# A change to a kernel

A Trainium2 kernel in raw Bass. Each change is traced through the code before it is run; then its result is given, and at the end why.

## The inputs

The reference program's inputs, by name, type and shape:

~~~text
x: float32 [16, 56, 128]
ctx_1024: float32 [16, 1500, 128]
L0_attn_Wqk_t: float32 [128, 128]
L0_attn_Wv_t: float32 [128, 128]
L0_attn_Wo_t: float32 [128, 128]
L0_attn_tau_t: float32 [16, 1, 1]
L0_attn_Wqk_c: float32 [128, 128]
L0_attn_Wv_c: float32 [128, 128]
L0_attn_Wo_c: float32 [128, 128]
L0_attn_tau_c: float32 [8, 1, 1]
L0_attn_ln1_w: float32 [128]
L0_attn_ln1_b: float32 [128]
L0_attn_ln2_w: float32 [128]
L0_attn_ln2_b: float32 [128]
L0_attn_gamma1: float32 [128]
L0_attn_gamma2: float32 [128]
L0_xattn_wq: float32 [128, 128]
L0_xattn_bq: float32 [128]
L0_xattn_wk: float32 [128, 128]
L0_xattn_bk: float32 [128]
L0_xattn_wv: float32 [128, 128]
L0_xattn_bv: float32 [128]
L0_xattn_wo: float32 [128, 128]
L0_xattn_bo: float32 [128]
L0_ffn_gate_w: float32 [8, 128]
L0_ffn_wg: float32 [8, 512, 128]
L0_ffn_wu: float32 [8, 512, 128]
L0_ffn_wd: float32 [8, 128, 512]
~~~

## The kernel

This version passes the check below. Parts that the changes do not touch are left out, as marked.

~~~python
from contextlib import ExitStack
import numpy as np
import concourse.bass as bass
from concourse import mybir
F32 = mybir.dt.float32
F32R = mybir.dt.float32r
ALU = mybir.AluOpType
ACT = mybir.ActivationFunctionType
AX = mybir.AxisListType
B, N, D, S = 16, 56, 128, 1500
H, DH = 16, 8
CH, CD = 8, 16
E, I = 8, 512
EPS = 1e-5
PAIRS = B // 2
PITCH = 64
HQ = H * N
HALF = HQ // 2
# ... lines 19 to 21 left out
QT7 = HQ // 128
IT = I // 128
TT = B * N // 128
GH = 4
GROUPS = H // GH
SHIFT_ROW = 3 * GH * DH
# ... lines 28 to 33 left out
        self.engine, self.sem, self.n = engine, sem, 0
# ... lines 35 to 40 left out
        self.engine = engine
        return self
def shape_constants():
    row = np.arange(128)
    ident = np.eye(128)
    head = (row[:, None] // DH == np.arange(H)[None, :]) * 1.0
    den = (row[:, None] == 32 * (row[None, :] // 32) + 16) * 1.0
    quarter = (row[:, None] // DH % 4 == np.arange(4)[None, :]) * 1.0
    block = np.where(row[:, None] // CD == row[None, :] // CD, 0.0, OFF_BLOCK)
    before = np.broadcast_to((np.arange(E)[None, :] < np.arange(E)[:, None]) * 1.0, (128, E, E)).reshape(128, -1)
    parts = {"ident": ident, "den": den, "block": block,
             "ones": np.ones((128, 128)), "head": head, "quarter": quarter, "before": before}
# ... lines 53 to 57 left out
    return np.concatenate(lots, axis=1), at
def build(nc, x_in, ctx_in, mats_in, rows_in, cols_in, gate_in, consts_in, const_at, wgu_in, wd_in, out):
    ctx = ExitStack()
    with ctx:
# ... lines 62 to 65 left out
        PS = ctx.enter_context(nc.psum_tensor("PS", [128, 8, 512], F32))
        X = sb("X", [128, PAIRS, D])
# ... lines 68 to 75 left out
        C = {n: consts[:, a:a + w] for n, (a, w) in const_at.items()}
# ... lines 77 to 81 left out
        Tb = T[:, :].rearrange("p (b n) -> p b n", n=PITCH)
# ... lines 83 to 90 left out
        def layernorm(dve, step, number, src, dst, ready):
# ... lines 92 to 99 left out
            for p in range(PAIRS):
                last = nc.vector.tensor_scalar(dst[:, p, :], src[:, p, :], moments[:, p, 0:1], rstd[:, p:p + 1],
                                               ALU.subtract, ALU.mult)
# ... lines 103 to 116 left out
        def exists(n, count):
            return not isinstance(n, int) or n < count
        def later(n, first):
            return not isinstance(n, int) or n >= first
# ... lines 121 to 125 left out
        values = sb("values", [KR, 2, KT, H // 2, 32])
# ... lines 127 to 135 left out
        STACK_DMAS = 3 * GROUPS
# ... lines 137 to 140 left out
        def load_ctx(sp, b, j):
            sp.dma_start(ctxT[:, j, :], ctx_in[bass.ds(b, 1), :, :].rearrange("a p k -> p (a k)")
                         ).then_inc(ctx_loaded[j], 16)
        def project_keys(pe, b, j, u, c, bank=MISC):
# ... lines 145 to 148 left out
        def project_values(pe, b, j, u, c, bank=MISC):
# ... lines 150 to 161 left out
        def read_keys(act, b, j, u, c, bank=MISC):
            if later(b, 1):
                act.wait_ge(k_lo_ready, KC * (b - 1) + c + 1)
            act.wait_ge(k_projected, KC * b + c + 1)
            k = slice(KW * c, KW * c + KW)
            if c == 0 and later(b, 2):
# ... lines 168 to 171 left out
        def split_keys(pool, b, j, u):
            if later(b, 2):
                pool.wait_ge(stack_loaded[j], 16 * STACK_DMAS * u)
            for c in range(KC):
                pool.wait_ge(k_ready, KC * b + c + 1)
                k = slice(KW * c, KW * c + KW)
                nc.gpsimd.tensor_tensor(k_lo[:, j, k], k_full[:, k], k_hi[:, j, k].bitcast(F32), ALU.subtract
                                        ).then_inc(k_lo_ready, 1)
        def read_values(dve, b, j, c, bank=MISC):
            dve.wait_ge(v_projected, KC * b + c + 1)
            if c == 0 and later(b, 2):
                dve.wait_ge(pv_done, KT * (b - 1))
            nc.vector.tensor_tensor(
                values[:, j, 4 * c:4 * c + 4, :, 0:2 * DH],
# ... lines 186 to 191 stand in the diff
        with s1:
            Z = sb1("Z", [128, PAIRS, D])
            Y = sb1("Y", [128, PAIRS, D])
            qkT = sb1("qkT", [128, PAIRS * 128])
            v_all = sb1("v_all", [N, B, D])
            coef = sb1("coef", [128, 3])
            scaled = sb1("scaled", [128, PAIRS * 128])
# ... lines 199 to 206 stand in the diff
            probsT = sb1("probsT", [N, 2, H, 128])
            heads_out = sb1("heads_out", [128, 2, 2, 4 * PITCH])
            wo_quarter = sb1("wo_quarter", [128, 4, D])
            wo_scaled = sb1("wo_scaled", [128, 2, D])
            gram_left = sb1("gram_left", [128, B, D])
            gram_right = sb1("gram_right", [128, B, D])
            gram = sb1("gram", [128, B, D])
            gmin = sb1("gmin", [128, B])
            gsum = sb1("gsum", [128, B])
# ... lines 216 to 226 left out
            qk_copied = sem("qk_copied")
            v_copied = sem("v_copied")
            blocks_dve = sem("blocks_dve")
            blocks_pool = sem("blocks_pool")
            logits_done = sem("logits_done")
            max_done = sem("max_done")
            shifted_ready = sem("shifted_ready")
# ... lines 234 to 253 left out
            mixed = sem("mixed")
            mixed_copied = sem("mixed_copied")
            outc_done = sem("outc_done")
            x1_ready = sem("x1_ready")
            HEADS = PS[:, 6, :]
# ... lines 259 to 270 stand in the diff
                    sp.dma_start(X[:, :, :], x_in).then_inc(x_loaded, 16)
                    sp.dma_start(consts[:, :], consts_in).then_inc(consts_loaded, 16)
                    sp.dma_start(cols[:, :], cols_in).then_inc(consts_loaded, 16)
                    sp.dma_start(rows[:, :, :], rows_in).then_inc(consts_loaded, 16)
                    sp.dma_start(mats[:, :, :], mats_in).then_inc(weights_loaded, 16)
# ... lines 276 to 279 left out
                def _(pool):
                    nc.gpsimd.memset(minus_half[:, :], -0.5).then_inc(eps_added, 1)
                    layernorm_power(pool, 0)
                    layernorm_power(pool, 1)
                    pool.wait_ge(consts_loaded, 48)
                    pool.wait_ge(scaled_ready, 1)
# ... lines 286 to 297 stand in the diff
                    def turn(p, j, u):
                        if exists(p + 3, PAIRS):
                            blocks(p + 3, 1 - j)
                    pipelined(pool, turn, PAIRS)
# ... lines 302 to 307 left out
                def _(act):
# ... lines 309 to 317 left out
                    def copy_qk(p, j):
                        if later(p, 2):
                            act.wait_ge(logits_done, p - 1)
                        nc.scalar.copy(qk_pair[:, j, :], qkT[:, bass.ts(p, 128)]).then_inc(qk_copied, 1)
                    def copy_v(p, j):
                        nc.scalar.copy(v_pair[:, j, :, :], v_all[:, bass.ts(p, 2), :]).then_inc(v_copied, 1)
                    def exp(p, j):
                        act.wait_ge(shifted_ready, p + 1)
                        nc.scalar.activation(probs[:, j, :], probs[:, j, :], ACT.Exp).then_inc(exp_ready, 1)
# ... lines 327 to 330 left out
                        nc.scalar.copy(v_all[:, 4 * c:4 * c + 4, :],
                                       PS[0:N, 4 + c, :].rearrange("p (b d) -> p b d", b=4)).then_inc(v_all_ready, 1)
                    act.wait_ge(v_all_ready, 4)
                    copy_v(0, 0)
                    copy_v(1, 1)
                    exp(0, 0)
                    def turn(p, j, u):
                        if exists(p + 2, PAIRS):
                            copy_qk(p + 2, j)
                        for a in range(2):
                            for c in range(2):
                                act.wait_ge(turned, 4 * p + 2 * a + c + 1)
                                h0 = 8 * a + 4 * c
                                last = nc.scalar.copy(probsT[:, j, h0:h0 + 4, :],
                                                      PS[0:N, 4 + c, :].rearrange("p (h n) -> p h n", h=4))
                            last.then_inc(turned_copied[a], 1)
                            if a == 0 and exists(p + 1, PAIRS):
                                exp(p + 1, 1 - j)
                        act.wait_ge(pv1_done, p + 1)
                        nc.scalar.copy(heads_out[:, j, :, :], HEADS.rearrange("p (e n) -> p e n", e=2)
                                       ).then_inc(pv1_copied, 1)
                        if exists(p + 2, PAIRS):
                            copy_v(p + 2, j)
                    pipelined(act, turn, PAIRS)
                    for c in range(KC):
                        read_keys(act, 0, 0, 0, c)
                    for c in range(2):
                        act.wait_ge(y_turned, c + 3)
                        once = PS[:, c, :].rearrange("p (b n) -> p b n", n=PITCH).unsqueeze(2)
                        nc.scalar.activation(T2[:, 8 * c:8 * c + 8, :, :], once.broadcast_to([128, B // 2, 2, PITCH]),
                                             ACT.Identity, bias=COL["ln2_b"], scale=COL["ln2_w"]).then_inc(y_copied, 1)
                    for c in range(4):
                        act.wait_ge(qkc_projected, c + 1)
                        r = slice(PITCH, 2 * PITCH)
# ... lines 365 to 382 left out
                def _(dve):
# ... lines 384 to 386 left out
                    layernorm(dve, step, 0, X, Z, z_ready)
# ... lines 388 to 390 left out
                    nc.vector.tensor_scalar(coef[:, 0:1], COL["tau_t"], 2.0 / DH ** 0.5, None, ALU.mult)
                    nc.vector.tensor_scalar(coef[:, 1:2], COL["tau_t"], -1.0 / DH ** 0.5, None, ALU.mult)
                    nc.vector.tensor_scalar(coef[:, 2:3], COL["tau_c"], -2.0 / N ** 0.5, None, ALU.mult
                                            ).then_inc(coef_ready, 1)
                    dve.wait_ge(coef_ready, 1)
                    dve.wait_ge(qk_read, 2)
                    nc.vector.tensor_scalar(scaled[:, :], qkT[:, :], coef[:, 0:1], None, ALU.mult)
# ... lines 398 to 425 stand in the diff
                        nc.vector.tensor_reduce(out=row_sum[:, j, :], in_=tile, axis=AX.X, op=ALU.add).then_inc(sum_done, 1)
                        dve.wait_ge(sum_done, p + 1)
                        nc.vector.reciprocal(row_sum[:, j, :], row_sum[:, j, :]).then_inc(inverse_done, 1)
                        dve.wait_ge(inverse_done, p + 1)
# ... lines 430 to 437 stand in the diff
                            step.mark(nc.vector.tensor_tensor(wo_scaled[:, 1, :], MAT["Wo_c"], ROW["gamma2"], ALU.mult))
                            step.wait()
                            for k in range(4):
                                last = nc.vector.tensor_scalar(wo_quarter[:, k, :], wo_scaled[:, 0, :],
                                                               C["quarter"][:, k:k + 1], None, ALU.mult)
                            last.then_inc(wo_ready, 1)
                    shift(0, 0)
                    normalise(0, 0)
                    def add_heads(p):
                        dve.wait_ge(out1_done, p + 1)
                        nc.vector.tensor_tensor(Z[:, bass.ds(p, 1), :], Z[:, bass.ds(p, 1), :], OUT1.unsqueeze(1), ALU.add
                                                ).then_inc(out1_added, 1)
# ... lines 450 to 457 stand in the diff
                            normalise(p + 1, 1 - j)
                    pipelined(dve, turn, PAIRS)
                    add_heads(PAIRS - 1)
                    dve.wait_ge(out1_added, PAIRS)
                    layernorm(dve, step, 2, Z, Y, y_ready)
                    step.mark(nc.vector.tensor_tensor(X[:, :, :], X[:, :, :], Z[:, :, :], ALU.add))
                    dve.wait_ge(left_filled, 1)
                    step.mark(nc.vector.memset(gram_left[PITCH // 2:PITCH, :, :], 0.0))
                    step.wait()
                    for c in range(4):
                        dve.wait_ge(qkc_projected, c + 1)
                        for side, r in ((gram_right, PITCH), (gram_left, N)):
# ... lines 470 to 472 left out
                    mask = C["block"].unsqueeze(1).broadcast_to([128, 8, D])
                    for c in range(2):
                        part = gram[:, 8 * c:8 * c + 8, :]
                        dve.wait_ge(gram_done, c + 1)
                        step.mark(nc.vector.scalar_tensor_tensor(
                            part, PS[:, 2 * c:2 * c + 2, :].rearrange("p a (b d) -> p (a b) d", b=4), coef[:, 2:3], mask,
                            ALU.mult, ALU.add))
                        step.wait()
                        nc.vector.tensor_reduce(out=gmin[:, 8 * c:8 * c + 8], in_=part, axis=AX.X, op=ALU.min
                                                ).then_inc(gram_shift, 1)
                    for c in range(2):
# ... lines 484 to 487 left out
                        nc.vector.tensor_tensor(part, part, total.unsqueeze(2).broadcast_to([128, 8, D]), ALU.mult
# ... lines 489 to 492 left out
                    for c in range(2):
                        dve.wait_ge(outc_done, c + 1)
                        nc.vector.tensor_tensor(X[:, 4 * c:4 * c + 4, :], X[:, 4 * c:4 * c + 4, :],
# ... lines 496 to 500 left out
                def _(pe):
                    def turn_tokens(number):
                        for c in range(2):
                            pe.wait_ge(y_ready, 2 * number + c + 1)
                            for p in range(4):
                                last = nc.tensor.transpose(PS[:, c, 128 * p:128 * p + 128], Y[:, 4 * c + p, :], C["ident"])
# ... lines 507 to 511 left out
                        pe.wait_ge(y_copied, c + 1)
                        nc.tensor.matmul(PS[:, 2 + c, :], MAT["Wqk_t"], T[:, c * 512:(c + 1) * 512], start=True, stop=True
                                         ).then_inc(qk_projected, 1)
                    for b in range(B):
                        mm = nc.tensor.matmul(PS[0:N, 4 + b // 4, 128 * (b % 4):128 * (b % 4) + 128], Tb[:, b, 0:N],
# ... lines 517 to 540 stand in the diff
                                                       probs[:, j, (8 * a + h) * N:(8 * a + h + 1) * N], C["ident"])
                            if h % 4 == 3:
                                last.then_inc(turned, 1)
                    def attend(p, j):
                        pe.wait_ge(v_all_ready, 4)
                        pe.wait_ge(v_copied, p + 1)
                        pe.wait_ge(turned_copied[1], p + 1)
                        for e in range(2):
                            for k in range(4):
                                last = nc.tensor.matmul(
                                    PS[32 * k:32 * k + 32, 6, 256 * e:256 * e + 256], v_pair[:, j, e, 32 * k:32 * k + 32],
                                    probsT[:, j, 4 * k:4 * k + 4, PITCH * e:PITCH * e + PITCH], start=True, stop=True)
                        last.then_inc(pv1_done, 1)
                    def project_heads(p, j):
                        pe.wait_ge(pv1_copied, p + 1)
                        if later(p, 1):
                            pe.wait_ge(out1_added, p)
                        if not isinstance(p, int) or p + 1 < PAIRS:
                            pe.wait_ge(probs_ready, p + 2)
                        for k in range(4):
                            for e in range(2):
                                last = nc.tensor.matmul(PS[PITCH * e:PITCH * e + PITCH, 7, 0:D],
                                                        heads_out[:, j, e, PITCH * k:PITCH * k + PITCH], wo_quarter[:, k, :],
# ... lines 564 to 572 stand in the diff
                    def turn(p, j, u):
                        if later(p, 1):
# ... lines 575 to 590 stand in the diff
                    first_keys(pe, 0)
                    turn_tokens(1)
                    pe.wait_ge(y_copied, 4)
                    for b in range(B):
                        twice = T2[:, b, :, :].rearrange("p a n -> p (a n)")
# ... lines 596 to 600 left out
                    for c in range(2):
                        nc.tensor.matmul(PS[:, 6 + c, :], MAT["Wv_c"], T2[:, 8 * c:8 * c + 8, 0, :], start=True, stop=True
                                         ).then_inc(vc_projected, 1)
                    for b in range(B):
# ... lines 605 to 607 left out
                        r = slice(0, PITCH + N)
# ... lines 609 to 623 left out
                    for c in range(2):
                        for p in range(4 * c, 4 * c + 4):
                            for e in range(2):
                                last = nc.tensor.matmul(
                                    PS[PITCH * e:PITCH * e + PITCH, 4 + c, 128 * (p % 4):128 * (p % 4) + 128],
                                    qkT[:, 128 * p + PITCH * e:128 * p + PITCH * e + PITCH], gram[:, 2 * p + e, :],
# ... lines 630 to 637 left out
        def load_gate_up(sp, e, j):
            sp.dma_start(w_gate_up[:, j, :], wgu_in[bass.ds(e, 1), :, :].rearrange("a p n -> p (a n)")
                         ).then_inc(gate_up_loaded[j], 16)
        def load_down(sp, e, j):
            sp.dma_start(w_down[:, j, :, :], wd_in[bass.ds(e, 1), :, :, :].rearrange("a p t n -> p (a t) n")
# ... lines 643 to 646 left out
        with s2:
# ... lines 648 to 653 left out
            HALF_TILES = [slice(0, -(-HALF // 128)), slice(-(-HALF // 128), QT7)]
# ... lines 655 to 683 left out
            def max_bank(b, n):
                return BANK_OF["max", n] if later(b, 1) else (n + 4) % 6
            def turn_bank(b, a):
                return bank("turn", a) if later(b, 1) else MISC
            q_all = sb2("q_all", [128, B * PITCH])
            Y2 = q_all[:, :].rearrange("p (a d) -> p a d", a=PAIRS)
            q_hi = sb2("q_hi", [128, B * PITCH], F32R)
            k_stack = sb2("k_stack", [SHIFT_ROW + 1, 2, GROUPS, S], F32R)
            q_block_hi = sb2("q_block_hi", [128, 2, HQ], F32R)
            q_copies = sb2("q_copies", [SHIFT_ROW, GROUPS, B, N], F32R)
            q_stack = sb2("q_stack", [128, 2, HQ], F32R)
            chunk_max = sb2("chunk_max", [128, QT7, KC])
            P = sb2("P", [KR, RING, HQ])
# ... lines 697 to 726 left out
            with nc.Block() as block:
                @block.sync
                def _(sp):
                    def load_stack(b, j):
# ... lines 731 to 734 left out
                        for q, part in enumerate((k_hi, k_lo, k_hi)):
                            for g in range(GROUPS):
                                sp.dma_start(k_stack[32 * q:32 * q + 32, j, g, :].bitcast(F32),
                                             part[32 * g:32 * g + 32, j, :].bitcast(F32)).then_inc(stack_loaded[j], 16)
                    def load_copies():
                        sp.wait_ge(q_split, 2)
                        for q, part in enumerate((q_hi[:, :].bitcast(F32), q_hi[:, :].bitcast(F32), q_all[:, :])):
                            for g in range(GROUPS):
                                sp.dma_start(q_copies[32 * q:32 * q + 32, g, :, :].bitcast(F32),
                                             part[32 * g:32 * g + 32].rearrange("p (b n) -> p b n", n=PITCH)
# ... lines 745 to 752 left out
                    for j in range(2):
                        for g in range(GROUPS):
# ... lines 755 to 761 left out
                    def period(b, j, u):
                        if exists(b + 1, B):
                            load_stack(b + 1, 1 - j)
                            load_shift(b + 1, 1 - j, 0)
                        if exists(b + 3, B):
                            sp.wait_ge(v_projected, KC * (b + 2))
                            load_ctx(sp, b + 3, 1 - j)
                        if exists(b + 1, B):
# ... lines 770 to 775 left out
                def _(pool):
# ... lines 777 to 779 left out
                    def blocks(b, j):
                        q = q_hi[:, :].bitcast(F32).rearrange("p (b n) -> p b n", n=PITCH)[:, bass.ds(b, 1), 0:N]
                        nc.gpsimd.tensor_tensor(q_block_hi[:, j, :].rearrange("p (h n) -> p h n", h=H),
                                                q.broadcast_to([128, H, N]),
                                                C["head"].unsqueeze(2).broadcast_to([128, H, N]), ALU.mult
                                                ).then_inc(q_blocks, 1)
                    def stack_queries(b, j):
                        lay = [SHIFT_ROW, GROUPS, GH, N]
                        own = C["quarter"][0:SHIFT_ROW, :].unsqueeze(1).unsqueeze(3).broadcast_to(lay)
                        nc.gpsimd.tensor_tensor(
                            q_stack[0:SHIFT_ROW, j, :].rearrange("p (g h n) -> p g h n", g=GROUPS, h=GH),
                            q_copies[:, :, bass.ds(b, 1), :].bitcast(F32).broadcast_to(lay), own, ALU.mult
                            ).then_inc(q_stacked, 1)
                    pool.wait_ge(q_split, 1)
                    blocks(0, 0)
                    blocks(1, 1)
                    pool.wait_ge(copies_loaded, 16 * STACK_DMAS)
                    stack_queries(0, 0)
                    def period(b, j, u):
                        if exists(b + 1, B):
                            if later(b, 1):
                                pool.wait_ge(s_done, KT * b)
                            stack_queries(b + 1, 1 - j)
                        if exists(b + 2, B):
                            pool.wait_ge(max_scored, QT7 * KC * (b + 1))
                            blocks(b + 2, j)
# ... lines 806 to 808 left out
                def _(act):
# ... lines 810 to 814 left out
                    def negate_rows(b, j, u, a):
                        if a == 0 and later(b, 2):
                            act.wait_ge(shift_loaded[j], 16 * QT7 * u)
                        act.wait_ge(max_turned, 2 * b + a + 1)
                        r = slice(0, HALF_TILES[a].stop - HALF_TILES[a].start)
                        nc.scalar.mul(neg_rows[r, j, a, :], turn_bank(b, a)[r, 0:128], -1.0).then_inc(rows_ready, 1)
                    def exps(b, t):
                        act.wait_ge(s_done, KT * b + t + 1)
                        if later(b, 1) or t >= RING:
                            act.wait_ge(pv_done, KT * b + t - RING + 1)
                        nc.scalar.activation(P[:, t % RING, :].rearrange("p (a n) -> p a n", a=2),
                                             PS[0:KR, 2 * (t % 2):2 * (t % 2) + 2, 0:HALF], ACT.Exp).then_inc(p_ready, 1)
# ... lines 827 to 832 left out
                    def period(b, j, u):
                        for t in range(KT):
                            exps(b, t)
                            if exists(b + 2, B) and t in KEY_SLOTS:
                                c = KEY_SLOTS.index(t)
                                read_keys(act, b + 2, j, u + 1, c, bank("key", c))
                            if exists(b + 1, B) and t in TURN_SLOTS:
                                negate_rows(b + 1, 1 - j, u if j == 0 else u + 1, TURN_SLOTS.index(t))
                            if t == SUMS_SLOT and later(b, 1):
# ... lines 842 to 845 left out
                def _(dve):
                    step = steps_of["dve"].again(dve)
                    layernorm(dve, step, 3, X, Y2, y2_ready)
                    dve.wait_ge(y2_ready, 2)
                    nc.vector.tensor_tensor(X[:, :, :], X[:, :, :], ROW["bo"].unsqueeze(1).broadcast_to([128, PAIRS, D]),
                                            ALU.add).then_inc(o_scaled, 1)
                    projected = PS[:, 2:4, :].rearrange("p a n -> p (a n)")
                    for c, part in enumerate((slice(0, 2 * PITCH), slice(2 * PITCH, B * PITCH))):
                        dve.wait_ge(q_projected, c + 1)
                        step.mark(nc.vector.tensor_scalar(q_all[:, part], projected[:, part], COL["bq"], DH ** -0.5,
                                                          ALU.add, ALU.mult))
# ... lines 857 to 859 left out
                        nc.vector.tensor_tensor(q_all[:, part], q_all[:, part], q_hi[:, part].bitcast(F32), ALU.subtract
                                                ).then_inc(q_split, 1)
                    def take_max(b, j, n):
                        dve.wait_ge(max_scored, QT7 * KC * b + n + 1)
                        nc.vector.tensor_reduce(out=chunk_max[:, n // KC, n % KC:n % KC + 1],
                                                in_=PS[:, max_bank(b, n), 0:KW], axis=AX.X, op=ALU.max
                                                ).then_inc(max_taken, 1)
                    def join_max(b, a):
                        tiles = HALF_TILES[a]
                        dve.wait_ge(max_taken, QT7 * KC * b + tiles.stop * KC)
                        if later(b, 1):
                            dve.wait_ge(max_turned, 2 * b)
                        nc.vector.tensor_reduce(out=max_turn[:, a, 0:tiles.stop - tiles.start], in_=chunk_max[:, tiles, :],
                                                axis=AX.X, op=ALU.max).then_inc(max_ready, 1)
# ... lines 874 to 879 left out
                    def invert(b, a):
                        half = slice(2 * N * a, 2 * N * a + 2 * N)
                        dve.wait_ge(den_done, b + 1)
                        nc.vector.reciprocal(heads_out2[:, half], DEN[:, half]).then_inc(den_inverted, 1)
                    def scale_heads(b):
                        dve.wait_ge(den_inverted, 2 * b + 2)
                        nc.vector.tensor_tensor(heads_out2[:, :], heads_out2[:, :], heads_sum[:, :], ALU.mult
                                                ).then_inc(o_scaled, 1)
                    def residual(b, j, u):
                        dve.wait_ge(out_done, b + 1)
                        r = slice(PITCH * j, PITCH * j + N)
                        nc.vector.tensor_tensor(X[r, bass.ds(u, 1), :], X[r, bass.ds(u, 1), :],
                                                OUT2[r, :].unsqueeze(1), ALU.add).then_inc(x2_ready, 1)
                    take_chunks(0, 0, range(QT7 * KC))
                    take_chunks(1, 1, range(AHEAD))
                    def period(b, j, u):
                        for t in range(KT):
                            first, second, third = max_chunks(t)
                            mb, mj = max_batch(b, j, t)
                            if exists(mb, B):
                                take_chunks(mb, mj, first)
                            if exists(b + 1, B) and t in VALUE_SLOTS:
                                c = VALUE_SLOTS.index(t)
                                read_values(dve, b + 1, 1 - j, c, bank("value", c))
                            if later(b, 1):
# ... lines 905 to 910 left out
                            if exists(mb, B):
# ... lines 912 to 919 left out
                def _(pe):
                    pe.wait_ge(v_ready, KC)
                    first_keys(pe, 1)
                    for c in range(2):
                        pe.wait_ge(y2_ready, c + 1)
                        for p in range(4):
                            last = nc.tensor.transpose(PS[:, c, 128 * p:128 * p + 128], Y2[:, 4 * c + p, :], C["ident"])
# ... lines 927 to 936 left out
                    def max_scores(b, j, n):
# ... lines 938 to 941 left out
                        if later(b, 1):
# ... lines 943 to 950 left out
                    def turn_max(b, a):
                        pe.wait_ge(max_ready, 2 * b + a + 1)
                        if later(b, 1):
# ... lines 954 to 956 left out
                        nc.tensor.transpose(turn_bank(b, a)[:, 0:128], max_turn[:, a, :], C["ident"]).then_inc(max_turned, 1)
                    def scores(b, j, u, t):
# ... lines 959 to 962 left out
                        if later(b, 1) or t >= 2:
                            pe.wait_ge(p_ready, KT * b + t - 1)
                        if t == KT - 1 and exists(b + 2, B):
                            pe.wait_ge(k_lo_ready, KC * (b + 3))
                        for g in range(GROUPS):
                            o = g % 2 * GH * N
                            last = nc.tensor.matmul(PS[0:KR, 2 * (t % 2) + g // 2, o:o + GH * N],
                                                    k_stack[:, j, g, KR * t:KR * t + KR],
                                                    q_stack[0:SHIFT_ROW + 1, j, g * GH * N:(g + 1) * GH * N],
                                                    start=True, stop=True)
                        last.then_inc(s_done, 1)
                    def weigh(b, j, t):
                        pe.wait_ge(p_ready, KT * b + t + 1)
                        if t == 0:
                            if later(b, 1):
# ... lines 978 to 987 left out
                    def denominators(b):
                        pe.wait_ge(o_copied, b + 1)
                        nc.tensor.matmul(DEN, C["den"], heads_sum[:, :], start=True, stop=True
                                         ).then_inc(den_done, 1)
                    def project_out(b, j):
                        pe.wait_ge(o_scaled, b + 2)
                        take_bank(BANK_OF["out", 0], (x2_ready, b + 1))
                        for n in range(4):
                            last = nc.tensor.matmul(OUT2[PITCH * j:PITCH * j + N, :], heads_out2[:, N * n:N * n + N],
# ... lines 997 to 1008 left out
                    pe.wait_ge(ones_loaded, 16 * 2 * GROUPS)
                    def period(b, j, u):
# ... lines 1011 to 1013 left out
                        for t in range(KT):
# ... lines 1015 to 1017 left out
                            if exists(mb, B):
                                for n in first:
                                    max_scores(mb, mj, n)
                            if exists(b + 2, B) and t in KEY_SLOTS:
# ... lines 1022 to 1024 left out
                            if exists(b + 1, B) and t in VALUE_SLOTS:
# ... lines 1026 to 1028 left out
                            if later(b, 1):
# ... lines 1030 to 1033 left out
                            if exists(b + 1, B) and t in TURN_SLOTS:
                                turn_max(b + 1, TURN_SLOTS.index(t))
                            if exists(mb, B):
                                for n in second:
                                    max_scores(mb, mj, n)
                            if t in WEIGH_SLOTS:
                                q = WEIGH_SLOTS.index(t) - 1
                                for w in range(QUAD):
                                    if q >= 0:
                                        weigh(b, j, QUAD * q + w)
                                    elif later(b, 1):
                                        weigh(b - 1, 1 - j, KT - QUAD + w)
                            if exists(mb, B):
# ... lines 1047 to 1056 left out
        with s3:
# ... lines 1058 to 1065 left out
            gated = sb3("gated", [128, 2, HALF])
# ... lines 1067 to 1110 left out
            with nc.Block() as block:
                @block.sync
                def _(sp):
                    sp.wait_ge(y3_ready, 2)
                    for b, n, tile, row, size in moves:
                        r0 = PITCH * (b % 2) + n
                        sp.dma_start(X3[row:row + size, tile, :], X[r0:r0 + size, b // 2, :]).then_inc(moved, 16)
                    def period(e, j, u):
                        if not isinstance(e, int) or e + 1 < E:
                            if later(e, 1):
# ... lines 1121 to 1131 left out
                def _(pool):
                    def split(e, j):
                        pool.wait_ge(w_rounded, e + 1)
                        nc.gpsimd.tensor_tensor(w_lo[:, j, :], w_gate_up[:, j, :], w_hi[:, j, :].bitcast(F32), ALU.subtract
# ... lines 1136 to 1143 left out
                def _(act):
                    def round_weights(e, j, u):
                        if later(e, 2):
# ... lines 1147 to 1151 left out
                    for c in range(2):
                        act.wait_ge(y3_turned, c + 1)
                        rows_, part = slice(c * HALF, (c + 1) * HALF), PS[:, c, :].rearrange("p (b n) -> p b n", n=PITCH)
                        for dst in (T_hi, T3):
                            last = nc.scalar.copy(dst[:, rows_].rearrange("p (b n) -> p b n", n=N), part[:, :, 0:N])
                        last.then_inc(y3_copied, 1)
                    def period(e, j, u):
                        for k in range(UNITS):
                            act.wait_ge(gate_done, UNITS * e + k + 1)
                            if later(e, 1) or k >= 2:
                                act.wait_ge(hidden_ready, UNITS * e + k - 1)
                            nc.scalar.activation(gated[:, k % 2, :], PS[:, k % 2, 0:HALF], ACT.Silu
# ... lines 1164 to 1171 left out
                def _(dve):
                    step = steps_of["dve"].again(dve)
                    dve.wait_ge(x2_ready, B)
                    layernorm(dve, step, 4, X, Y3, y3_ready)
                    dve.wait_ge(y3_copied, 2)
                    for c in range(2):
                        part = slice(c * HALF, (c + 1) * HALF)
                        nc.vector.tensor_tensor(T_lo[:, part], T3[:, part], T_hi[:, part].bitcast(F32), ALU.subtract
                                                ).then_inc(*((summed, FREE_BANKS) if c == 0 else (t_split, 1)))
                    def route(k):
                        all_pairs = [128, TT, E, E]
                        if k == 0:
# ... lines 1184 to 1187 left out
                            nc.vector.tensor_reduce(out=best[:, :], in_=logit[:, :, :], axis=AX.X, op=ALU.max)
                            other = logit[:, :, :].unsqueeze(2).broadcast_to(all_pairs)
                            own = logit[:, :, :].unsqueeze(3).broadcast_to(all_pairs)
                            nc.vector.tensor_tensor(beats[:, :, :, :], other, own, ALU.is_gt)
                            step.mark(nc.vector.tensor_tensor(ties[:, :, :, :], other, own, ALU.is_equal))
                        if k == 1:
                            step.wait()
                            nc.vector.tensor_tensor(weight[:, :, :], logit[:, :, :],
                                                    best[:, :].unsqueeze(2).broadcast_to([128, TT, E]), ALU.subtract
                                                    ).then_inc(route_shifted, 1)
                            before = C["before"].rearrange("p (e f) -> p e f", e=E).unsqueeze(1).broadcast_to(all_pairs)
# ... lines 1199 to 1234 left out
                    def period(e, j, u):
                        for k in range(UNITS):
# ... lines 1237 to 1239 left out
                            nc.vector.tensor_tensor(
                                hidden[:, j, t, c * HALF:(c + 1) * HALF], gated[:, k % 2, :], PS[:, 2 + k % 2, 0:HALF],
                                ALU.mult).then_inc(hidden_ready, 1)
# ... lines 1243 to 1333 left out
~~~

## The check

Each version is built for the chip and then run in the instruction-level simulator with its race detector on. The run must end, and the outputs must be finite and agree with the reference within bounds. A version can fail by a data race, a semaphore race, a deadlock, NaN or inf, wrong values, a read of memory that it has not written, or a refusal by the build. The simulator fills memory that was never written with NaN and refuses most reads of bytes that still belong to an earlier tile.

## Change 1, to the kernel above

~~~diff
--- before.py
+++ after.py
@@ -186,6 +186,7 @@
                 bank[0:KR, :].rearrange("p (t g d) -> p t g d", t=4, g=H // 2),
                 ROW["bv"][0:KR].rearrange("p (g d) -> p g d", g=H // 2).unsqueeze(1)
                 .broadcast_to([KR, 4, H // 2, 2 * DH]), ALU.add).then_inc(v_ready, 1)
+        GW = GH * N
         s1 = ExitStack()
         def sb1(name, shape, dt=F32):
             return s1.enter_context(nc.sbuf_tensor(name, shape, dt))
@@ -199,8 +200,9 @@
             squared = sb1("squared", [128, PAIRS * 128])
             qk_pair = sb1("qk_pair", [128, 2, 128])
             v_pair = sb1("v_pair", [N, 2, 2, D])
-            q_block = sb1("q_block", [128, 2, 2, HQ])
-            q_square = sb1("q_square", [128, 2, 2, HQ])
+            q_block = sb1("q_block", [128, 2, 2, GW])
+            q_square = sb1("q_square", [128, 2, 2, GW])
+            T2 = sb1("T2", [128, B, 2, PITCH])
             row_max = sb1("row_max", [128, 2, H])
             row_sum = sb1("row_sum", [128, 2, H])
             probs = sb1("probs", [128, 2, HQ])
@@ -259,12 +261,10 @@
             OUT1 = PS[:, 7, 0:D]
             def batch_block(src, p, e):
                 v = src[:, :].rearrange("q (b n) -> q b n", n=PITCH)
-                return v[:, bass.ds(2 * p + e, 1), 0:N].broadcast_to([128, H, N])
+                return v[:, bass.ds(2 * p + e, 1), 0:N].broadcast_to([128, GH, N])
             def by_head(tile):
                 return tile.rearrange("p (h n) -> p h n", n=N)
-            T2 = q_block[:, :, :, :].rearrange("p a e n -> p (a e n)")[:, 0:2 * B * PITCH].rearrange(
-                "p (b a n) -> p b a n", b=B, a=2)
-            HEAD_MASK = C["head"].unsqueeze(2).broadcast_to([128, H, N])
+            QUARTER_MASK = C["quarter"].unsqueeze(2).broadcast_to([128, GH, N])
             with nc.Block() as block:
                 @block.sync
                 def _(sp):
@@ -286,12 +286,13 @@
                     def blocks(p, j):
                         if later(p, 2):
                             pool.wait_ge(logits_done, p - 1)
-                        if later(p, 1):
-                            nc.gpsimd.tensor_tensor(by_head(q_block[:, j, 0, :]), batch_block(scaled, p, 0), HEAD_MASK,
-                                                    ALU.mult)
+                        if later(p, 2):
+                            for e in range(2):
+                                nc.gpsimd.tensor_tensor(by_head(q_block[:, j, e, :]), batch_block(scaled, p, e),
+                                                        QUARTER_MASK, ALU.mult)
                         for e in range(2):
                             last = nc.gpsimd.tensor_tensor(by_head(q_square[:, j, e, :]), batch_block(squared, p, e),
-                                                           HEAD_MASK, ALU.mult)
+                                                           QUARTER_MASK, ALU.mult)
                         last.then_inc(blocks_pool, 1)
                     for p in range(3):
                         blocks(p, p % 2)
@@ -398,28 +399,24 @@
                     nc.vector.scalar_tensor_tensor(squared[:, :], qkT[:, :], coef[:, 1:2], qkT[:, :], ALU.mult, ALU.mult
                                                    ).then_inc(scaled_ready, 1)
                     def blocks(p, j):
-                        if later(p, 2):
-                            dve.wait_ge(logits_done, p - 1)
-                        for e in range(1 if later(p, 1) else 0, 2):
+                        for e in range(2):
                             last = nc.vector.tensor_tensor(by_head(q_block[:, j, e, :]), batch_block(scaled, p, e),
-                                                           HEAD_MASK, ALU.mult)
+                                                           QUARTER_MASK, ALU.mult)
                         last.then_inc(blocks_dve, 1)
-                    def logit_half(j, a):
-                        return by_head(PS[:, 2 * j + a, 0:HALF])
+                    def by_group(tile):
+                        return tile.rearrange("p (g h) -> p g h", g=GROUPS)
                     def shift(p, j):
                         dve.wait_ge(logits_done, p + 1)
-                        for a in range(2):
-                            last = nc.vector.tensor_reduce(out=row_max[:, j, 8 * a:8 * a + 8], in_=logit_half(j, a),
-                                                           axis=AX.X, op=ALU.max)
-                        last.then_inc(max_done, 1)
+                        logits = PS[:, 0:GROUPS, 256 * j:256 * j + GW].rearrange("p g (h n) -> p g h n", h=GH)
+                        nc.vector.tensor_reduce(out=by_group(row_max[:, j, :]), in_=logits, axis=AX.X, op=ALU.max
+                                                ).then_inc(max_done, 1)
                         dve.wait_ge(max_done, p + 1)
                         if later(p, 2):
                             dve.wait_ge(turned, 4 * (p - 1))
-                        for a in range(2):
-                            last = nc.vector.tensor_tensor(
-                                by_head(probs[:, j, a * HALF:(a + 1) * HALF]), logit_half(j, a),
-                                row_max[:, j, 8 * a:8 * a + 8].unsqueeze(2).broadcast_to([128, 8, N]), ALU.subtract)
-                        last.then_inc(shifted_ready, 1)
+                        nc.vector.tensor_tensor(
+                            probs[:, j, :].rearrange("p (g h n) -> p g h n", g=GROUPS, h=GH), logits,
+                            by_group(row_max[:, j, :]).unsqueeze(3).broadcast_to([128, GROUPS, GH, N]), ALU.subtract
+                            ).then_inc(shifted_ready, 1)
                     def normalise(p, j):
                         dve.wait_ge(exp_ready, p + 1)
                         tile = by_head(probs[:, j, :])
@@ -430,8 +427,8 @@
                         nc.vector.tensor_tensor(tile, tile, row_sum[:, j, :].unsqueeze(2).broadcast_to([128, H, N]),
                                                 ALU.mult).then_inc(probs_ready, 1)
                     dve.wait_ge(scaled_ready, 1)
-                    for p in range(3):
-                        blocks(p, p % 2)
+                    for p in range(2):
+                        blocks(p, p)
                         if p == 1:
                             dve.wait_ge(weights_loaded, 32)
                             nc.vector.tensor_tensor(wo_scaled[:, 0, :], MAT["Wo_t"], ROW["gamma1"], ALU.mult)
@@ -450,8 +447,6 @@
                     def turn(p, j, u):
                         if exists(p + 1, PAIRS):
                             shift(p + 1, 1 - j)
-                        if exists(p + 3, PAIRS):
-                            blocks(p + 3, 1 - j)
                         if later(p, 1):
                             add_heads(p - 1)
                         if exists(p + 1, PAIRS):
@@ -517,24 +512,26 @@
                                               MAT["Wv_t"], start=True, stop=True)
                         if b % 4 == 3:
                             mm.then_inc(v1_projected, 1)
-                    def logit_products(p, j, a):
-                        if a == 0:
+                    def logit_products(p, j):
+                        if not later(p, 2):
                             pe.wait_ge(blocks_dve, p + 1)
-                            pe.wait_ge(blocks_pool, p + 1)
-                            pe.wait_ge(qk_copied, p + 1)
-                            if later(p, 2):
-                                pe.wait_ge(shifted_ready, p - 1)
-                        for e in range(2):
-                            nc.tensor.matmul(PS[PITCH * e:PITCH * e + PITCH, 2 * j + a, 0:HALF],
-                                             qk_pair[:, j, PITCH * e:PITCH * e + PITCH],
-                                             q_block[:, j, e, a * HALF:(a + 1) * HALF], start=True, stop=False)
-                    def logit_squares(p, j, a):
-                        for e in range(2):
-                            last = nc.tensor.matmul(PS[PITCH * e:PITCH * e + PITCH, 2 * j + a, 0:HALF],
-                                                    C["ones"][:, 0:PITCH],
-                                                    q_square[:, j, e, a * HALF:(a + 1) * HALF], start=False, stop=True)
-                        if a == 1:
-                            last.then_inc(logits_done, 1)
+                        pe.wait_ge(blocks_pool, p + 1)
+                        pe.wait_ge(qk_copied, p + 1)
+                        if later(p, 2):
+                            pe.wait_ge(shifted_ready, p - 1)
+                        for g in range(GROUPS):
+                            r = slice(32 * g, 32 * g + 32)
+                            for e in range(2):
+                                rows_ = slice(PITCH * e, PITCH * e + PITCH)
+                                nc.tensor.matmul(PS[rows_, g, 256 * j:256 * j + GW], qk_pair[r, j, rows_],
+                                                 q_block[r, j, e, :], start=True, stop=False)
+                    def logit_squares(p, j):
+                        for g in range(GROUPS):
+                            r = slice(32 * g, 32 * g + 32)
+                            for e in range(2):
+                                last = nc.tensor.matmul(PS[PITCH * e:PITCH * e + PITCH, g, 256 * j:256 * j + GW],
+                                                        C["ones"][r, 0:PITCH], q_square[r, j, e, :], start=False, stop=True)
+                        last.then_inc(logits_done, 1)
                     def turn_probs(p, j, a):
                         for h in range(8):
                             last = nc.tensor.transpose(PS[0:N, 4 + h // 4, 128 * (h % 4):128 * (h % 4) + 128],
@@ -564,9 +561,8 @@
                                                         start=(k == 0), stop=(k == 3))
                         last.then_inc(out1_done, 1)
                     for p in range(2):
-                        for a in range(2):
-                            logit_products(p, p, a)
-                            logit_squares(p, p, a)
+                        logit_products(p, p)
+                        logit_squares(p, p)
                     pe.wait_ge(v_all_ready, 4)
                     pe.wait_ge(wo_ready, 1)
                     pe.wait_ge(probs_ready, 1)
@@ -575,16 +571,12 @@
                             project_heads(p - 1, 1 - j)
                         turn_probs(p, j, 0)
                         if exists(p + 2, PAIRS):
-                            logit_products(p + 2, j, 0)
+                            logit_products(p + 2, j)
                         pe.wait_ge(turned_copied[0], p + 1)
                         if exists(p + 2, PAIRS):
-                            logit_squares(p + 2, j, 0)
+                            logit_squares(p + 2, j)
                         turn_probs(p, j, 1)
-                        if exists(p + 2, PAIRS):
-                            logit_products(p + 2, j, 1)
                         attend(p, j)
-                        if exists(p + 2, PAIRS):
-                            logit_squares(p + 2, j, 1)
                     pipelined(pe, turn, PAIRS)
                     project_heads(PAIRS - 1, 1)
                     pe.wait_ge(out1_added, PAIRS)
~~~

### Trace

1. Hunks in order.
 - GW = 224 is added.
 - q_block and q_square shrink to [128,2,2,224]. T2 becomes its own [128,16,2,64] tensor.
 - batch_block broadcasts over 4 heads. QUARTER_MASK replaces HEAD_MASK.
 - Pool blocks: q_block is written for both e when p>=2, and q_square always.
 - DVE blocks: q_block only, for p=0,1, without the wait. shift reads banks 0..3 at column 256*j in one reduce and one subtract.
 - The DVE turn loses blocks.
 - PE: products and squares run per group g in bank g, on rows 32g..32g+31, at column 256*j. The waits are regrouped, and the prelude and turn are reordered.

2. Space and T2. q_block and q_square each fall from 2*2*896*4 = 14336 to 3584 bytes per partition. T2 adds 16*2*64*4 = 8192. The total falls by 13312 bytes. T2 is filled by the two printed activations `T2[:, 8 * c:8 * c + 8, :, :]`, and y_copied orders them before the matmuls through `pe.wait_ge(y_copied, 4)`. No unwritten read arises there.

3. Is the masked layout the right arithmetic? Row r belongs to head r//8, and group g holds rows 32g..32g+31, which are heads 4g..4g+3. The quarter mask is `row // DH % 4 == h`, so block column (h,n) on rows of group g is query n of head 4g+h. The matmul contracts only rows r = 32g..32g+31, giving head 4g+h in bank g, column 256*j+56h+n. The other rows contributed zero before. The square term uses `C["ones"][r, 0:PITCH]` over the same rows, so it agrees too. shift stores to probs as (g h n), which is head order, and row_max goes out as (g h). Values agree.

4. Operand legality. The matmul contracts 32 partitions starting at 0, 32, 64 or 96. Both operands start at the same partition, and the output is 64 partitions at 0 or 64 with 224 columns. Columns 256..479 lie within one 512-float bank. The DVE subtract has three free dimensions, as does the printed `beats` comparison. Only one of its tensor inputs is in PSUM, and both inputs start at quadrant 0. Nothing is refused here.

5. Row tiles on the tensor engine. The Trainium skill's PSUM page warns that two TensorE writes from different row tiles into one bank can collide. Here row tile g writes only bank g, in both products and squares, for e=0 and e=1. The closing index is `PS[rows_, g, ...]` beside `r = slice(32 * g, ...)`.

6. Accumulation bits. Product start=True on bank g, e=0 clears partitions 0-63 of the whole bank, including the other j half. Does any open group sit in that half? Pair p+1 finished its squares before products(p+2) in PE order, because logit_squares(p+2) is followed by turn p+1 and its products(p+3). Only one pair's groups are open at once; e=1 lives in quadrants 64-127. The turn_probs issued between them writes banks 4 and 5. The bits are sound, and finished data is not altered.

7. Block buffers and counts. For PE p=0 and 1, blocks_dve is waited to 1 and 2, and DVE supplies exactly 2 increments. Pool p=2 waits logits_done 1 before overwriting slot 0. That count implies PE passed blocks_dve 1 and read slot 0, so DVE's write is ordered before Pool's. A middle trip, Pool p=5: it waits logits_done 4, so pair 3 in slot 1 is finished. PE p=5 waits blocks_pool 6, incremented after all four Pool writes. Each core finishes its share in order, and the last instruction completes on all eight, so one increment covers the earlier ones. Pool reads scaled after `pool.wait_ge(scaled_ready, 1)`, whose increment follows DVE's write of scaled.

8. Deadlock. PE turn 0 products(2) needs blocks_pool 3 (Pool needs logits_done 1), qk_copied 3 (ACT needs logits_done 1) and shifted_ready 1 (from shift(0,0) in the DVE prelude). All come from earlier work. In turn 5, products(7) needs shifted_ready 6, that is shift(5), issued in DVE turn 4, and blocks_pool 8, which needs logits_done 6. In turns 6 and 7 exists(p+2) is false. No cycle is visible.

9. What separates DVE's reading of logits from PE's writing? The old code placed pair parity j in banks 2j and 2j+1: while DVE read banks 0,1 for pair 0, PE wrote banks 2,3 for pair 1. The new code places both parities in banks 0..3, at columns 0..223 and 256..479.

10. First trip by hand. PE runs products(0), squares(0), and increments logits_done to 1. It then goes to products(1), with waits blocks_dve 2, blocks_pool 2, qk_copied 2. The line `if later(p, 2): pe.wait_ge(shifted_ready, p - 1)` does not apply for p=1. DVE's shift(0,0) waits only logits_done 1, then reads `PS[:, 0:GROUPS, 0:224]` on all 128 partitions. products(1) writes banks 0..3 at columns 256..479, partitions 0-127. blocks_dve 2 comes before shift(0) in DVE's own order, so it says nothing about shift's end. Neither side waits for the other.

11. Middle trip, p=3, j=1. PE issues logit_products(5,1) after shifted_ready 4, that is shift(3). DVE turn 3 runs shift(4,0) after logits_done 5, which is pair 4. PE writes banks 0..3 at columns 256..479 for pair 5, and DVE may be reading banks 0..3 at columns 0..223 for pair 4. To be safe PE would have to see shifted_ready 5; it waits for 4. `turned_copied[0]` and `pv1_copied` concern other work. The indirect wait `probs_ready, p + 2` in project_heads(p) runs in turn p+1: before products(p+3) it implies shift(p+1), not shift(p+2), so it does not close the gap.

12. Do disjoint columns save it? The PSUM page states that two different engines in the same bank and quadrant collide even on disjoint columns, and that guards must be by bank × quadrant. The bytes do not overlap, but the bank does, in all four quadrants. The suspicion stands, from the first pair on.

13. Weighing. Values, masks, space, counts and row tiles hold. The one fault is the unordered PE write against DVE read in banks 0..3, first possible between products(1) or squares(1) and shift(0), and again at every pair through the loop. The check counts a PSUM bank conflict as a data race. The remaining doubt is whether the detector judges by bank or by bytes, or whether timing keeps the accesses apart. The forecast is a data race.

Verdict before the run: it fails with a data race (chance of passing: 14 in 100).

### Result

The version failed with a data race.

~~~text
PsumBankConflict: PSUM bank conflict (core 0): DVE READ(PS) and the earlier PE WRITE(PS) both use PSUM bank 0, partitions 0-31, and nothing orders them: the earlier instruction is PE instruction #43 and engine DVE is only synchronized with PE instructions through #42.
Prior Instruction I-699 :  PE Matmult wait:S[qk_copied]>=2 out=[dt.float32@PS_set+256:[[4096, 64], [1, 224]]] in=[dt.float32@q_block_set+448:[[896, 32], [1, 224]], dt.float32@qk_pair_set+128:[[256, 32], [1, 64]]] start_tensor_calc=True stop_tensor_calc=False tile_size=(32, 64) tile_position=(0, 0) 
Current Instruction I-464 : DVE TensorReduce wait:S[logits_done]>=1 out=[dt.float32@row_max_set:[[32, 128], [1, 16]]] in=[dt.float32@PS_set:[[4096, 128], [512, 4], [56, 4], [1, 56]]] op=AluOpType.max axis=AxisListType.X  update:S[max_done]++1
~~~

## Trying a fix

Step 10 found this fault: PE instruction #43, pair 1's product into `PS_set+256`, meets DVE's I-464 reading pair 0 in bank 0. A repair can make products(p) wait for shift(p-1); separating the parities by bank would put two row tiles into one bank.

~~~diff
--- before.py
+++ after.py
@@ -518,6 +518,6 @@
                         pe.wait_ge(blocks_pool, p + 1)
                         pe.wait_ge(qk_copied, p + 1)
-                        if later(p, 2):
-                            pe.wait_ge(shifted_ready, p - 1)
+                        if later(p, 1):
+                            pe.wait_ge(shifted_ready, p)
                         for g in range(GROUPS):
                             r = slice(32 * g, 32 * g + 32)
~~~

Products(p) now starts after shift(p-1), and shift(p) still waits for logits_done p+1, so the accesses to banks 0..3 alternate. The new risk is a cycle. In turn p, products(p+2) needs shift(p+1), whose logits_done p+2 and turned 4p come from PE turn p-1. DVE's preceding waits are met by PE turn p-1 or earlier too. The count closes in the prelude as well. A second fault hidden in left-out lines is the remaining doubt. Chance of passing: 88 in 100.

The patched version passed the check.

The run bears out the cause, and the patch cures the fault: each product waits for the preceding pair's shift. What it gives up is the overlap of one pair's shift with the next pair's logit products; the row tiles, smaller blocks and column halves stay. The forecast's freedom from deadlock rested partly on left-out lines, `pipelined` among them, and the run upholds it. The patched version was not run on a chip.

## Why change 1 failed

The rule comes from the Trainium skill's PSUM page: two engines may not use one bank and quadrant unordered, even at disjoint columns.

In the passing kernel a wait for the shift two pairs back sufficed, because parity chose banks `2 * j + a`. The next pair's logits then went to other banks than those DVE was reading.

A chip would be harmed where the accesses overlap: the page reports error 1004 and wrong data in colliding reads.

The trace in hindsight. The forecast was right. Steps 9 and 10 decided it; step 12 supplied the bank rule.

Step 13 is false in "again at every pair through the loop": `logit_products` ends at pair 7, so only shifts 0 to 6 can meet a later logit write, and shift(7) meets none.

Step 11's counts hold on recount. Step 8, and the indirect orders in step 11, rest partly on left-out code: `pipelined` and lines of ACT's prelude; the `turn` bodies and `project_heads` are printed apart from that. The patched version keeps the order of the instructions, asks for a higher count and still ends, which upholds step 8.

Step 6 needs care in "issued between them": no `turn_probs` stands between a pair's products and its squares, only between one pair's groups and the next pair's. The bits are sound either way.

The result settles that the detector judges by bank and partition range, not by bytes, and that no wait ordered the two accesses.

To carry over. When double-buffered PSUM data moves from separate banks to column halves of shared banks, recheck each wait of the writer. Where another engine reads the other half in the same bank and quadrant, that read and the write must be ordered too, from the first pair on, not only the write and the read of the slot being reused.
